# A change to a kernel

A Trainium2 kernel in Tile for eight cores. Each change is traced through the code before it is run; then its result is given, and at the end why.

## The reference

~~~python
import numpy as np
import jax
import jax.numpy as jnp
def _softmax(x, axis=-1):
    return jax.nn.softmax(x, axis=axis)
def _gelu(x):
    return jax.nn.gelu(x, approximate=True)
def _silu(x):
    return jax.nn.silu(x)
def _sigmoid(x):
    return jax.nn.sigmoid(x)
def _layernorm(x, axis=-1, eps=1e-05):
    m = jnp.mean(x, axis=axis, keepdims=True)
    v = jnp.var(x, axis=axis, keepdims=True)
    return (x - m) / jnp.sqrt(v + eps)
def _scatter_add(tgt, idx, src, axis=0):
    return tgt.at[idx].add(src)
def _segment_sum(src, seg, n):
    return jax.ops.segment_sum(src, seg, n)
kernel_name = 'mk_adj_resnorm_d4_adj_r2_fe28ea'
def setup_float32(seed: int=0):
    np.random.seed(seed)
    _w = jnp.asarray
    def _rec_inputs():
        import jax
        import jax.numpy as jnp
        _gk = jax.random.key(0)
        x = -0.0005207 + 1.001 * jax.random.normal(jax.random.fold_in(_gk, 1), (16, 512, 64), jnp.float32)
        _w = (1.0 + jnp.arange(512, dtype=jnp.float32)) ** (-0.5)
        _w = _w / _w.mean()
        _pij = jnp.clip(0.03125 * _w[:, None] * _w[None, :], 0.0, 1.0)
        _a = jax.random.uniform(jax.random.fold_in(_gk, 2), (16, 512, 512)) < _pij
        _a = jnp.logical_or(_a, jnp.eye(512, dtype=bool))
        _af = _a.astype(jnp.float32)
        _af = _af * jax.random.uniform(jax.random.fold_in(_gk, 3), (16, 512, 512), jnp.float32, 0.05, 1)
        adj = _af
        return (x, adj)
    x, adj = _rec_inputs()
    def _L0_gnn_setup():
        import jax, jax.numpy as jnp
        import numpy as np
        key = jax.random.key(0)
        k1, k2 = jax.random.split(key)
        B, N, D = (8, 2048, 64)
        x = jax.random.normal(k1, (B, N, D), dtype=jnp.float32)
        A = jax.random.uniform(k2, (B, N, N), dtype=jnp.float32)
        return {'x': x, 'A': A}
    _L0_gnn_all = _L0_gnn_setup()
    _L0_gnn_in = {k: v for k, v in _L0_gnn_all.items() if k in ()}
    del _L0_gnn_all
    def _L1_gnn_setup():
        import jax, jax.numpy as jnp
        import numpy as np
        B, N, F_IN, F_OUT = (32, 1024, 64, 64)
        key = jax.random.key(0)
        k1, k2, k3 = jax.random.split(key, 3)
        vertices = jax.random.normal(k1, (B, N, F_IN), dtype=jnp.float32)
        g_mat = jax.random.uniform(k2, (B, N, N), dtype=jnp.float32)
        W = jax.random.normal(k3, (F_OUT, F_IN), dtype=jnp.float32) * (1.0 / np.sqrt(F_IN))
        return {'vertices': vertices, 'g_mat': g_mat, 'W': W}
    _L1_gnn_all = _L1_gnn_setup()
    _L1_gnn_in = {k: v for k, v in _L1_gnn_all.items() if k in ('W',)}
    del _L1_gnn_all
    def _L2_gnn_setup():
        import jax, jax.numpy as jnp
        import numpy as np
        K_ORDERS = 4
        def _cheb_forward(inputs, graph, weight, bias):
            B, N, C = inputs.shape
            eye = jnp.eye(N, dtype=graph.dtype)
            d = jnp.sum(graph, axis=-1) ** (-0.5)
            L = eye[None] - d[:, :, None] * graph * d[:, None, :]
            polys = [jnp.broadcast_to(eye, (B, N, N)), L]
            for _ in range(2, K_ORDERS):
                polys.append(2.0 * jnp.matmul(L, polys[-1]) - polys[-2])
            mul_L = jnp.stack(polys[:K_ORDERS], axis=0)
            prop = jnp.einsum('kbnm,bmc->kbnc', mul_L, inputs)
            out = jnp.einsum('kbnc,kcd->bnd', prop, weight[:, 0])
            return out + bias
        key = jax.random.key(0)
        k1, k2, k3 = jax.random.split(key, 3)
        B, N, C, D = (8, 512, 64, 64)
        inputs = jax.random.normal(k1, (B, N, C), dtype=jnp.float32)
        graph = jax.random.uniform(k2, (B, N, N), dtype=jnp.float32)
        weight = jax.random.normal(k3, (K_ORDERS, 1, C, D), dtype=jnp.float32) * (2.0 / (C + D)) ** 0.5
        bias = jnp.zeros((1, 1, D), dtype=jnp.float32)
        return {'inputs': inputs, 'graph': graph, 'weight': weight, 'bias': bias}
    _L2_gnn_all = _L2_gnn_setup()
    _L2_gnn_in = {k: v for k, v in _L2_gnn_all.items() if k in ('weight', 'bias')}
    del _L2_gnn_all
    def _L3_gnn_setup():
        import jax, jax.numpy as jnp
        import numpy as np
        B, L, F = (8, 2048, 64)
        key = jax.random.key(0)
        k1, k2, k3, k4 = jax.random.split(key, 4)
        text = jax.random.normal(k1, (B, L, F), dtype=jnp.float32)
        adj = jax.random.uniform(k2, (B, L, L), dtype=jnp.float32)
        weight = jax.random.normal(k3, (F, F), dtype=jnp.float32) * (1.0 / np.sqrt(F))
        bias = jax.random.normal(k4, (F,), dtype=jnp.float32) * 0.01
        return {'text': text, 'adj': adj, 'weight': weight, 'bias': bias}
    _L3_gnn_all = _L3_gnn_setup()
    _L3_gnn_in = {k: v for k, v in _L3_gnn_all.items() if k in ('weight', 'bias')}
    del _L3_gnn_all
    return {'x': x, 'adj': adj, 'L1_gnn_W': _L1_gnn_in['W'], 'L2_gnn_weight': _L2_gnn_in['weight'], 'L2_gnn_bias': _L2_gnn_in['bias'], 'L3_gnn_weight': _L3_gnn_in['weight'], 'L3_gnn_bias': _L3_gnn_in['bias']}
def reference_float32(x, adj, L1_gnn_W, L2_gnn_weight, L2_gnn_bias, L3_gnn_weight, L3_gnn_bias):
    import jax
    import jax.numpy as jnp
    def _L0_gnn_ref(x, A):
        import jax, jax.numpy as jnp
        import numpy as np
        deg = jnp.clip(jnp.sum(A, axis=2, keepdims=True), 1.0, None)
        A_norm = A / deg
        messages = jnp.matmul(A_norm, x)
        return messages
    def _L1_gnn_ref(vertices, g_mat, W):
        import jax, jax.numpy as jnp
        import numpy as np
        B, N, F_IN, F_OUT = (32, 1024, 64, 64)
        agg = jnp.einsum('bnm,bmf->bnf', g_mat, vertices)
        out = jnp.einsum('bnf,of->bno', agg, W)
        return out
    def _L2_gnn_ref(inputs, graph, weight, bias):
        import jax, jax.numpy as jnp
        import numpy as np
        K_ORDERS = 4
        def _cheb_forward(inputs, graph, weight, bias):
            B, N, C = inputs.shape
            eye = jnp.eye(N, dtype=graph.dtype)
            d = jnp.sum(graph, axis=-1) ** (-0.5)
            L = eye[None] - d[:, :, None] * graph * d[:, None, :]
            polys = [jnp.broadcast_to(eye, (B, N, N)), L]
            for _ in range(2, K_ORDERS):
                polys.append(2.0 * jnp.matmul(L, polys[-1]) - polys[-2])
            mul_L = jnp.stack(polys[:K_ORDERS], axis=0)
            prop = jnp.einsum('kbnm,bmc->kbnc', mul_L, inputs)
            out = jnp.einsum('kbnc,kcd->bnd', prop, weight[:, 0])
            return out + bias
        return _cheb_forward(inputs, graph, weight, bias)
    def _L3_gnn_ref(text, adj, weight, bias):
        import jax, jax.numpy as jnp
        import numpy as np
        B, L, F = (8, 2048, 64)
        hidden = jnp.einsum('blf,fo->blo', text, weight)
        out = jnp.einsum('bij,bjo->bio', adj, hidden)
        return out + bias
    x = _layernorm(x + _L0_gnn_ref(x, adj), axis=-1)
    x = _layernorm(x + _L1_gnn_ref(x, adj, L1_gnn_W), axis=-1)
    x = _layernorm(x + _L2_gnn_ref(x, adj, L2_gnn_weight, L2_gnn_bias), axis=-1)
    x = _layernorm(x + _L3_gnn_ref(x, adj, L3_gnn_weight, L3_gnn_bias), axis=-1)
    return x
_drawn_inputs = setup_float32
def setup_float32(seed=0):
    import zlib
    import numpy as np
    out = dict(_drawn_inputs(seed))
    spreads = {'L2_gnn_bias': (0.0, 0.1)}
    factors = {'L3_gnn_bias': 8.0}
    for name, (base, spread) in spreads.items():
        noise = np.random.default_rng([zlib.crc32(name.encode()), seed]).standard_normal(out[name].shape)
        drawn = base * np.exp(spread * noise) if base else spread * noise
        out[name] = jnp.asarray(drawn.astype(out[name].dtype))
    for name, factor in factors.items():
        out[name] = (out[name] * factor).astype(out[name].dtype)
    return out
def setup_inputs():
    return {k: jnp.asarray(v).astype(jnp.bfloat16) for k, v in setup_float32(0).items()}
def reference(**inputs):
    out = reference_float32(**{k: v.astype(jnp.float32) for k, v in inputs.items()})
    return jax.tree.map(lambda v: v.astype(jnp.bfloat16), out)
~~~

## The kernel

This version passes the check below.

~~~python
import itertools
import concourse.tile as tile
from concourse import bass, mybir
from concourse.libnrt import PhysicalAddress, logical_to_physical_core_id
from concourse.masks import make_identity
from concourse.replica_groups import get_dma_mask_from_physical
BF = mybir.dt.bfloat16
F32 = mybir.dt.float32
ACTF = mybir.ActivationFunctionType
ALU = mybir.AluOpType
AX = mybir.AxisListType
SHARD = ("core_a", "core_b", "hbm")
P = 128
EPS = 1e-5
BETA = 0.5
CE = (32.0 * EPS) ** 0.5
ORDER = """
xt0 xte0/A xt1 xte1/V t001 te001/V w1a w1ae/V t000 t010 te000/V w1b dg00/A dc00/V xd00/G w1be t011 t101 t100 te010/V
xh00 xh11 te101/V te100/V te011/V xh01 dg01/A nd0/G t111 xh10 t110 xhe00/A dg10/P xhe01/A l000 dr0 te110/V dge10
dc01/G l0x00 te111/A xd01/V xhe11/A sd0 dg11/P l001 xhe10/A l0x01 dc10/V sq000/A dv0 dge11 rt000/A b3r l010 xd10/V
l0x10 dc11/G d20/V l011 xd11/A l0x11 sq001/V nd1/G rc000 rt001/V v1a ml000/V rc001 ml001/V n10p n10a bd0 sq010/A
rt010/A v1ae sq011/V rc010 rt011/A ml010/V rc011 n10b sq10a/A rt100/A ml011/A n11p v1b sq10b/V r3 rc100 rt101/V n11a
rc101 sm00 m100/V sm01 m101/V n11b v1be/A sd1 b2s h10p dv1 sq11a/A rt110/A h10b h10a sq11b/V v1ce rt111/V v2 nb1
rc110 he101/A he100/V sm10 rc111 sm11 m111/A hg01 h20p h20a h20b z0p0 m110/V he200/V h11p dr1 d21/G h11b h11a h30p
v2e/A he201/V h30a tw00 he110/V he111/A bd1 hg11 he300/V h30b he301/V tw01 twe01/V h21p h21a twe00/A h21b z0p1 tz00
tz01 he211/A tze01/A ya00 he210/V h31p tze00/V yb00 sq200/A rt200/A h31b he311/V tw11 h31a ya01 twe11/A yb01 tw10
he310/V tz11 twe10/A sq201/V tz10 rt201/A rc200 tze11/V ya11 tze10/V ya10 yb11 rc201 ml200/A ml201/V yb10 nb0
sq211/A n30p rt211/A sq210/V rt210/V rc210 ml210/A n30b rc211 n30a sq30b/V sq30a/V rt301/V rt300/V n31p ml211/V n31b
rc301 rc300 m301/A m300/V sq31b/V n31a sq31a/V rt311/V rt310/A rc311 rc310 m310/V m311/A
"""
BANKS = """
w1:6 w1b:6 cw3:6 u:0 v:1 xt0:7 xh00:3 t000:7 t010:4 xh01:2 t001:5 t011:5 dp00:0 dp01:0 y000:2 y200:3 y001:4 y201:2
y10a:2 y10b:1 y30a:7 y30b:4 h10a:2 h10b:7 h20a:7 h20b:3 h30a:7 h30b:5 tw00:3 tz00:5 tw01:2 tz01:2 xt1:6 xh10:7
t100:6 t110:0 xh11:4 t101:7 t111:1 dp10:6 dp11:0 y010:0 y210:5 y011:7 y211:1 y11a:4 y11b:5 y31a:0 y31b:6 h11a:4
h11b:2 h21a:4 h21b:1 h31a:7 h31b:4 tw10:5 tz10:7 tw11:1 tz11:4
"""
def input_shard_spec():
    return {"x": (SHARD, None, None), "adj": (SHARD, None, None)}
def route(arm):
    first = arm.logical - arm.logical % 8
    phys = [logical_to_physical_core_id(first + r, arm.node_id_4) for r in range(8)]
    incs = [get_dma_mask_from_physical(p, phys[0]).bit_count() for p in phys]
    return arm.logical % 8, PhysicalAddress.from_phys(phys[0], node_id=arm.node_id_4), incs
def bc(ap, n):
    return ap.unsqueeze(2).to_broadcast([ap.shape[0], ap.shape[1], n])
def kernel(tc: tile.TileContext, ins: dict, outs: list) -> None:
    nc = tc.nc
    x, adj = ins["x"], ins["adj"]
    out = outs[0]
    cnt = itertools.count()
    with tc.tile_pool(name="sb", bufs=1) as sb, \
         tc.tile_pool(name="ps", bufs=1, space=bass.MemoryType.PSUM) as ps:
        bank = dict(w.split(":") for w in BANKS.split())
        def pm(shape, name, dt=F32):
            return ps.tile(shape, dt, tag="k" + bank[name], bufs=1, name=name)
        def st(shape, dt, name):
            return sb.tile(shape, dt, name=name)
        V, A, G, T = nc.vector, nc.scalar, nc.gpsimd, nc.tensor
        def mm(out, lhsT, rhs, start, stop):
            return T.matmul(out, lhsT=lhsT, rhs=rhs, start=start, stop=stop, skip_group_check=True)
        every = [st([P, 8, 256], BF, f"every{b}") for b in range(2)]
        mine = [st([P, 4, 64], BF, "mine0"), every[1][:, 0, :].rearrange("p (j c) -> p j c", j=4)]
        order = {mybir.EngineType.PE, mybir.EngineType.Activation, mybir.EngineType.DVE, mybir.EngineType.Pool, mybir.EngineType.SP}
        with tc.collective(replica_groups=[list(range(8))], shared_outs=[every[0][:], every[1][:]], sems=5) as cc, \
             tc.manual_schedule(engines=order):
            xn = st([P, 2, 256], BF, "xn")
            w1 = st([P, 128], BF, "w1")
            adjn = [[st([P, 2, 512], BF, f"adjn{b}{h}") for h in range(2)] for b in range(2)]
            def load_adj(b, h):
                av = adj[b].rearrange("(p j) m -> p j m", j=4)
                nc.sync.dma_start(out=adjn[b][h][:], in_=av[:, 2 * h:2 * h + 2, :])
            nc.sync.dma_start(out=xn[:], in_=x.rearrange("b (p j) c -> p b (j c)", j=4))
            load_adj(0, 0)
            nc.sync.dma_start(out=w1[:64, :64], in_=ins["L1_gnn_W"][:, :])
            load_adj(0, 1)
            load_adj(1, 0)
            load_adj(1, 1)
            w3 = st([P, 64], BF, "w3")
            nc.sync.dma_start(out=w3[:64, :], in_=ins["L3_gnn_weight"][:, :])
            w2 = st([P, 5, 64], BF, "w2")
            nc.sync.dma_start(out=w2[:64, 0:4, :], in_=ins["L2_gnn_weight"].rearrange("k o c d -> c (k o) d"))
            b2 = st([64, 1], BF, "b2")
            nc.sync.dma_start(out=b2[:], in_=ins["L2_gnn_bias"].rearrange("a b d -> d (a b)"))
            b3 = st([64, 1], BF, "b3")
            nc.sync.dma_start(out=b3[:], in_=ins["L3_gnn_bias"].rearrange("(d o) -> d o", o=1))
            ones = st([P, 256], BF, "ones")
            V.memset(ones[:], 1.0)
            one = st([P, 1], F32, "one")
            V.memset(one[:], 1.0)
            warm = st([P, 1], F32, "warm")
            A.activation(warm[:], one[:], ACTF.Sqrt)
            hx1 = [st([P, 4, 130], BF, f"hx1{b}") for b in range(2)]
            hx3 = [st([P, 4, 130], BF, f"hx3{b}") for b in range(2)]
            for b in range(2):
                for t in (hx1[b], hx3[b]):
                    V.memset(t[:, :, 128:129], CE)
                    V.memset(t[:, :, 129:130], -CE)
            u = st([P, 4, 64], BF, "u")
            b3r = st([P, 128], BF, "b3r")
            r1w = st([P, 2, 128], BF, "r1w")
            r3 = st([P, 128], BF, "r3")
            V.memset(r1w[:, :, 64:], 0.0)
            V.memset(w1[64:, :], 0.0)
            V.memset(w1[:64, 64:], 0.0)
            V.memset(r3[64:, :], 0.0)
            ident = st([P, P], BF, "ident")
            make_identity(nc, ident[:])
            half = st([P, 2], F32, "half")
            vh = st([P, 2, 130], BF, "vh")
            xh = [st([P, 4, 130], BF, f"xh{b}") for b in range(2)]
            for t, v in ((half[:64, 0:1], 1.0), (half[:64, 1:2], 0.0), (half[64:, 0:1], 0.0), (half[64:, 1:2], 1.0),
                         (xh[0][:, :, 128:129], CE), (xh[0][:, :, 129:130], -CE), (xh[1][:, :, 128:129], CE), (xh[1][:, :, 129:130], -CE),
                         (vh[64:, 0, 128:130], 0.0), (vh[:64, 0, 128:129], CE / (64 * BETA)), (vh[:64, 0, 129:130], -CE / (64 * BETA)),
                         (w3[64:, :], 0.0), (w2[64:, :, :], 0.0), (w2[:64, 4, :], 0.0), (u[64:, :, :], 0.0), (b3r[64:, :], 0.0)):
                G.memset(t, v)
            cen = st([P, 2, 64], BF, "cen")
            V.tensor_scalar(cen[:], ident[:, :64].unsqueeze(1).to_broadcast([P, 2, 64]), 1.0 / 64, None, op0=ALU.subtract)
            for q in range(2):
                rows = slice(64 * q, 64 * q + 64)
                V.tensor_scalar(r1w[rows, q, 64:], ident[rows, rows], 1.0 / 64, None, op0=ALU.subtract)
            V.tensor_scalar(r3[:64, 64:], ident[:64, :64], 1.0 / 64, None, op0=ALU.subtract)
            mult = st([P, 3, 64], BF, "mult")
            V.tensor_scalar(mult[:, 0, :], ident[:, :64], 1.0 / 64, -1.0, op0=ALU.subtract, op1=ALU.mult)
            V.tensor_scalar(mult[:, 1, :], ident[:, :64], 2.0, None, op0=ALU.mult)
            V.tensor_scalar(mult[:, 2, :], ident[:, :64], 4.0, None, op0=ALU.mult)
            junk = ps.tile([P, 256], F32, tag="k0", bufs=1, name="junk")
            def fill(n):
                for _ in range(n):
                    T.matmul(junk[:], lhsT=ones[:, :128], rhs=ones[:], start=True, stop=True)
            S = [dict() for _ in range(2)]
            L = {}
            at = [st([P, 4, 512], BF, f"at{b}") for b in range(2)]
            sq = [st([P, 66], BF, f"sq{i}") for i in range(4)]
            sqi = itertools.count()
            wide = st([P, 512], BF, "wide")
            step = {}
            w1p = st([P, 64], BF, "w1p")
            w3m = st([64, 1], F32, "w3m")
            w3j = st([64, 64], BF, "w3j")
            b2s = st([64, 1], F32, "b2s")
            def on(name, *args):
                def put(f):
                    step[name] = lambda *eng: f(*args, *eng)
                    return f
                return put
            copy = {"V": V.tensor_copy, "A": A.copy}
            def scale_cols(e, out, in_, sc):
                if e == "V":
                    V.tensor_tensor(out, in_, bc(sc, in_.shape[2]), op=ALU.mult)
                else:
                    for j in range(in_.shape[1]):
                        A.mul(out[:, j, :], in_[:, j, :], sc[:, j:j + 1])
            def blk(b, k, j):
                return at[b][:, k, j * 128:(j + 1) * 128]
            def square(e, y, mv):
                if e == "A":
                    for i in range(2):
                        A.activation(sq[next(sqi) % 4][:], y[:, i, :], ACTF.Square, accum_out=mv[:, 3 * i + 2:3 * i + 3])
                else:
                    V.bn_stats(mv, y.rearrange("p j c -> p c j"))
            @on("w1a")
            def _():
                L["w1"] = pm([P, 64], "w1")
                mm(L["w1"][:], w1[:], cen[:, 0, :], True, True)
            @on("w1ae")
            def _(e):
                copy[e](w1p[:], L["w1"][:])
            @on("w1b")
            def _():
                L["w1b"] = pm([P, 64], "w1b")
                mm(L["w1b"][:], cen[:], w1p[:], True, True)
            @on("w1be")
            def _():
                V.tensor_tensor(r1w[:, :, :64], L["w1b"][:].unsqueeze(1).to_broadcast([P, 2, 64]), bc(half[:], 64), op=ALU.mult)
            @on("v1a")
            def _():
                t = L["cw3"] = pm([P, 64], "cw3")
                mm(t[:], cen[:], w3[:], True, True)
            @on("v1b")
            def _():
                t = L["u"] = pm([P, 4, 64], "u")
                w = [w2[:, k:k + 2, :] for k in range(4)]
                eye, neg, two, four = ident[:, :64], mult[:, 0, :], mult[:, 1, :], mult[:, 2, :]
                sums = (((w[0], cen[:, 0, :]), (w[2], neg), (ident[:], cen[:, 0, :])), ((w[3], eye),),
                        ((w[1], eye), (w[2], two), (w[3], eye)), ((w[2], eye), (w[3], four)))
                for k, terms in enumerate(sums):
                    for i, (l, r) in enumerate(terms):
                        mm(t[:, k, :], l, r, k == 0 and i == 0, i == len(terms) - 1)
            @on("v1ae")
            def _():
                A.activation(w3j[:], L["cw3"][:64, :], ACTF.Copy, scale=1.0 / 64, accum_out=w3m[:])
            @on("v1be")
            def _(e):
                copy[e](u[:64, 1:, :], L["u"][:64, 1:, :])
            @on("v1ce")
            def _():
                V.tensor_scalar(u[:64, 0, :], L["u"][:64, 0, :], b2s[:, 0:1], None, op0=ALU.add)
            @on("b2s")
            def _():
                G.tensor_scalar(b2s[:], b2[:], 1.0 / (64 * BETA), None, op0=ALU.mult)
            @on("r3")
            def _():
                V.tensor_scalar(r3[:64, :64], L["cw3"][:64, :], w3m[:, 0:1], None, op0=ALU.subtract)
            @on("v2")
            def _():
                t = L["v"] = pm([P, 2, 128], "v")
                for k in range(2):
                    mm(t[:, k, :], u[:, 2 * k:2 * k + 2, :], r3[:], k == 0, True)
            @on("v2e")
            def _(e):
                copy[e](vh[:, :, 0:128], L["v"][:])
            @on("b3r")
            def _():
                G.tensor_copy(b3r[:64, :], b3[:].to_broadcast([64, 128]))
            def rsqrt(s, n, name, h):
                ss, rt, sc = s["mv" + n][:, h, 2:6:3], s["rt" + n][:, 2 * h:2 * h + 2], s["s" + n][:, 2 * h:2 * h + 2]
                first = {}
                @on("rt" + name)
                def _(e):
                    first["e"] = e
                    if e == "A":
                        A.activation(rt, ss, ACTF.Sqrt, scale=1.0 / 64)
                    else:
                        V.reciprocal(rt, ss)
                @on("rc" + name)
                def _():
                    if first["e"] == "A":
                        V.reciprocal(sc, rt)
                    else:
                        A.activation(sc, rt, ACTF.Sqrt, scale=64.0)
            for b in range(2):
                s = S[b]
                for n in ("deg", "degc", "ndeg", "nrdeg", "nrdeg2", "sd", "d", "bd"):
                    s[n] = st([P, 4], F32, f"{n}{b}")
                for n in "0123":
                    for m in ("rt", "s"):
                        s[m + n] = st([P, 4], F32, f"{m}{n}{b}")
                    s["mv" + n] = st([P, 2, 6], F32, f"mv{n}{b}")
                s["xt"] = st([P, 256], BF, f"xt{b}")
                s["xh"] = xh[b]
                s["dg"] = st([P, 4, 128], BF, f"dg{b}")
                s["z0"] = st([P, 4, 64], BF, f"z0{b}")
                s["zz"] = st([P, 4, 128], BF, f"zz{b}")
                s["zw"] = st([P, 4, 128], BF, f"zw{b}")
                s["t1"] = st([P, 512], BF, f"t1{b}")
                s["t2"] = st([P, 512], BF, f"t2{b}")
                @on(f"xt{b}", b, s)
                def _(b, s):
                    s["xtp"] = pm([P, 256], f"xt{b}", BF)
                    for q in range(2):
                        T.transpose(s["xtp"][:, q * 128:(q + 1) * 128], xn[:, b, q * 128:(q + 1) * 128], ident[:])
                @on(f"xte{b}", b, s)
                def _(b, s, e):
                    copy[e](s["xt"][:], s["xtp"][:])
                for q in range(2):
                    @on(f"xh{b}{q}", b, s, q)
                    def _(b, s, q):
                        t = s["xhp", q] = pm([P, 2, 128], f"xh{b}{q}")
                        mm(t[:], s["xt"][:, q * 128:(q + 1) * 128], r1w[:], True, True)
                    @on(f"xhe{b}{q}", s, q)
                    def _(s, q, e):
                        copy[e](s["xh"][:, 2 * q:2 * q + 2, 0:128], s["xhp", q][:])
                    for h in range(2):
                        @on(f"t{b}{h}{q}", b, s, h, q)
                        def _(b, s, h, q):
                            tb = s["tp", h, q] = pm([P, 2, 256], f"t{b}{h}{q}", BF)
                            for k in range(2):
                                for j in range(2):
                                    T.transpose(tb[:, k, j * 128:(j + 1) * 128],
                                                adjn[b][h][:, j, bass.DynSlice(2 * q + k, 128, 4)], ident[:])
                        @on(f"te{b}{h}{q}", b, s, h, q)
                        def _(b, s, h, q, e):
                            copy[e](at[b][:, 2 * q:2 * q + 2, h * 256:h * 256 + 256], s["tp", h, q][:])
                for h in range(2):
                    hs = slice(2 * h, 2 * h + 2)
                    @on(f"dg{b}{h}", b, s, h, hs)
                    def _(b, s, h, hs, e):
                        if e == "P":
                            dp = s["dp", h] = pm([P, 2], f"dp{b}{h}")
                            for j in range(2):
                                for k in range(4):
                                    mm(dp[:, j:j + 1], blk(b, k, 2 * h + j), ones[:, 0:1], j == 0 and k == 0, k == 3)
                        else:
                            for j in range(2):
                                A.activation(wide[:], adjn[b][h][:, j, :], ACTF.Copy, accum_out=s["deg"][:, 2 * h + j:2 * h + j + 1])
                    @on(f"dge{b}{h}", s, h, hs)
                    def _(s, h, hs):
                        V.tensor_copy(s["deg"][:, hs], s["dp", h][:])
                    @on(f"dc{b}{h}", s, hs)
                    def _(s, hs, e):
                        {"V": V, "G": G}[e].tensor_scalar(s["degc"][:, hs], s["deg"][:, hs], 1.0, None, op0=ALU.max)
                    @on(f"xd{b}{h}", s, h)
                    def _(s, h, e):
                        for j in (2 * h, 2 * h + 1):
                            if e == "A":
                                A.mul(s["dg"][:, j, :], ident[:], s["degc"][:, j:j + 1])
                            else:
                                {"V": V, "G": G}[e].tensor_scalar(s["dg"][:, j, :], ident[:], s["degc"][:, j:j + 1], None, op0=ALU.mult)
                @on(f"nd{b}", s)
                def _(s, e):
                    {"V": V, "G": G}[e].tensor_scalar(s["ndeg"][:], s["deg"][:], -1.0, None, op0=ALU.mult)
                @on(f"dr{b}", s)
                def _(s):
                    V.reciprocal(s["nrdeg"][:], s["ndeg"][:])
                @on(f"d2{b}", s)
                def _(s, e):
                    {"V": V, "G": G}[e].tensor_scalar(s["nrdeg2"][:], s["nrdeg"][:], 2.0, None, op0=ALU.mult)
                @on(f"sd{b}", s)
                def _(s):
                    A.activation(s["sd"][:], s["deg"][:], ACTF.Sqrt)
                @on(f"dv{b}", s)
                def _(s):
                    V.reciprocal(s["d"][:], s["sd"][:])
                @on(f"bd{b}", s)
                def _(s):
                    G.tensor_scalar(s["bd"][:], s["d"][:], BETA, None, op0=ALU.mult)
                for h in range(2):
                    @on(f"sm{b}{h}", s, slice(2 * h, 2 * h + 2))
                    def _(s, hs):
                        V.tensor_tensor(s["s1"][:, hs], s["s1"][:, hs], s["d"][:, hs], op=ALU.mult)
                for h in range(2):
                    hs = slice(2 * h, 2 * h + 2)
                    @on(f"l0{b}{h}", b, s, h)
                    def _(b, s, h):
                        y = s["y0", h] = pm([P, 2, 130], f"y0{b}{h}")
                        for j in range(2):
                            for k in range(4):
                                mm(y[:, j, 0:128], blk(b, k, 2 * h + j), s["xh"][:, k, 0:128], j == 0 and k == 0, False)
                    @on(f"l0x{b}{h}", s, h)
                    def _(s, h):
                        for j in range(2):
                            mm(s["y0", h][:, j, :], s["dg"][:, 2 * h + j, :], s["xh"][:, 2 * h + j, :], False, True)
                    @on(f"ya{b}{h}", b, s, h)
                    def _(b, s, h):
                        y = s["y2", h] = pm([P, 2, 130], f"y2{b}{h}")
                        for j in range(2):
                            l = s["t2"][:, (2 * h + j) * 128:(2 * h + j + 1) * 128]
                            mm(y[:, j, 0:128], l, vh[:, 1, 0:128], j == 0, False)
                    @on(f"yb{b}{h}", s, h)
                    def _(s, h):
                        for j in range(2):
                            l = s["t1"][:, (2 * h + j) * 128:(2 * h + j + 1) * 128]
                            mm(s["y2", h][:, j, :], l, vh[:, 0, :], False, True)
                    for n, hx in (("0", hx1[b]), ("2", hx3[b])):
                        @on(f"sq{n}{b}{h}", s, n, h)
                        def _(s, n, h, e):
                            square(e, s["y" + n, h][:, :, 64:130], s["mv" + n][:, h, :])
                        rsqrt(s, n, f"{n}{b}{h}", h)
                        @on(f"ml{n}{b}{h}", s, n, h, hs, hx)
                        def _(s, n, h, hs, hx, e):
                            scale_cols(e, hx[:, hs, 0:128], s["y" + n, h][:, :, 0:128], s["s" + n][:, hs])
                @on(f"nb{b}", b, s)
                def _(b, s):
                    s["y3"] = [pm([P, 2, 66], f"y3{b}{i}") for i in "ab"]
                    for y in s["y3"]:
                        mm(y[:, :, 0:64], b3r[:], cen[:], True, False)
                for n, hx in (("1", hx1[b]), ("3", hx3[b])):
                    @on(f"n{n}{b}p", b, s, n, hx)
                    def _(b, s, n, hx):
                        if n == "1":
                            s["y1"] = [pm([P, 2, 66], f"y{n}{b}{i}") for i in "ab"]
                        y = s["y" + n]
                        for j in range(4):
                            for k in range(2):
                                mm(y[j // 2][:, j % 2, 0:64], blk(b, k, j), hx[:, k, 0:64], n == "1" and j % 2 == 0 and k == 0, False)
                    for h in range(2):
                        hs = slice(2 * h, 2 * h + 2)
                        @on(f"n{n}{b}{'ab'[h]}", b, s, n, hx, h)
                        def _(b, s, n, hx, h):
                            y = s["y" + n][h]
                            for j in range(2):
                                for k in (2, 3):
                                    mm(y[:, j, 0:64], blk(b, k, 2 * h + j), hx[:, k, 0:64], False, False)
                                mm(y[:, j, :], ident[:], hx[:, 2 * h + j, 64:130], False, True)
                        @on(f"sq{n}{b}{'ab'[h]}", s, n, h)
                        def _(s, n, h, e):
                            square(e, s["y" + n][h][:], s["mv" + n][:, h, :])
                        rsqrt(s, n, f"{n}{b}{h}", h)
                        @on(f"m{n}{b}{h}", b, s, n, h, hs)
                        def _(b, s, n, h, hs, e):
                            dst = s["z0"] if n == "1" else mine[b]
                            scale_cols(e, dst[:, hs, :], s["y" + n][h][:, :, 0:64], s["s" + n][:, hs])
                @on(f"z0p{b}", s)
                def _(s):
                    G.tensor_tensor(s["zz"][:, :, 0:64], s["z0"][:], bc(s["bd"][:], 64), op=ALU.add)
                for i in (1, 2, 3):
                    src = (s["z0"][:], s["zw"][:, :, 0:64], s["zw"][:, :, 64:128])[i - 1]
                    dst = (s["zw"][:, :, 0:64], s["zw"][:, :, 64:128], s["zz"][:, :, 64:128])[i - 1]
                    @on(f"h{i}{b}p", b, s, i, src)
                    def _(b, s, i, src):
                        y = s["hp", i] = [pm([P, 2, 64], f"h{i}{b}{q}") for q in "ab"]
                        for j in range(4):
                            for k in range(2):
                                mm(y[j // 2][:, j % 2, :], blk(b, k, j), src[:, k, :], j % 2 == 0 and k == 0, False)
                    for h in range(2):
                        @on(f"h{i}{b}{'ab'[h]}", b, s, i, src, h)
                        def _(b, s, i, src, h):
                            for j in range(2):
                                for k in (2, 3):
                                    mm(s["hp", i][h][:, j, :], blk(b, k, 2 * h + j), src[:, k, :], False, k == 3)
                        @on(f"he{i}{b}{h}", s, i, dst, h)
                        def _(s, i, dst, h, e):
                            hs = slice(2 * h, 2 * h + 2)
                            if i > 1:
                                scale_cols(e, dst[:, hs, :], s["hp", i][h][:], s["nrdeg2"][:, hs])
                            elif e == "A":
                                t = s["mz", h] = st([P, 2, 64], F32, f"mz{next(cnt)}")
                                scale_cols(e, t[:], s["hp", i][h][:], s["nrdeg"][:, hs])
                            else:
                                for j in (2 * h, 2 * h + 1):
                                    V.scalar_tensor_tensor(dst[:, j, :], s["hp", i][h][:, j % 2, :], s["nrdeg"][:, j:j + 1], s["z0"][:, j, :], op0=ALU.mult, op1=ALU.add)
                        if i == 1:
                            @on(f"hg{b}{h}", s, dst, h)
                            def _(s, dst, h):
                                hs = slice(2 * h, 2 * h + 2)
                                G.tensor_tensor(dst[:, hs, :], s["mz", h][:], s["z0"][:, hs, :], op=ALU.add)
                for n, src, dst in (("z", s["zz"], s["t1"]), ("w", s["zw"], s["t2"])):
                    for h in range(2):
                        @on(f"t{n}{b}{h}", b, s, n, h, src)
                        def _(b, s, n, h, src):
                            p = s["tp" + n, h] = pm([P, 256], f"t{n}{b}{h}", BF)
                            for j in range(2):
                                T.transpose(p[:, j * 128:(j + 1) * 128], src[:, 2 * h + j, :], ident[:])
                        @on(f"t{n}e{b}{h}", s, n, h, dst)
                        def _(s, n, h, dst, e):
                            copy[e](dst[:, h * 256:h * 256 + 256], s["tp" + n, h][:])
            fill(9)
            for name in ORDER.split():
                n, *e = name.split("/")
                step[n](*e)
            ov = out.rearrange("(r b) (p j) c -> b p r (j c)", b=2, j=4)
            own = [mine[b][:, :, :].rearrange("p j c -> p (j c)") for b in range(2)]
            nc.sync.dma_start(out=ov[0][:, 0, :], in_=own[0])
            groups = [[slice(1, 4), slice(4, 8)], [slice(1, 3), slice(3, 5), slice(5, 8)]]
            sems = [cc.sems[:2], cc.sems[2:]]
            for arm in tc.SwitchCoreId([mybir.EngineType.Pool, mybir.EngineType.SP]):
                rank, home, incs = route(arm)
                for b in range(2):
                    for g, rs in enumerate(groups[b]):
                        if rs.start <= rank < rs.stop:
                            cc.remote_dma(every[b][:, rank, :], own[b], remote_sem=sems[b][g], pid=home.pnc, routing_id=home.rid,
                                          dma_engine_mask=get_dma_mask_from_physical(arm.pa.phys, home.phys))
                if rank == 0:
                    cc.wait_entry_barrier(synchronizes=[every[0][:], every[1][:]])
                    for b in range(2):
                        for g, rs in enumerate(groups[b]):
                            cc.wait_inc(sems[b][g], sum(incs[rs]), acquire=[every[b][:, rs, :]])
                            if b == 1 and g == 0:
                                rs = slice(0, rs.stop)
                            nc.sync.dma_start(out=ov[b][:, rs, :], in_=every[b][:, rs, :])
~~~

## The check

Each version is built for the chip and then run in the instruction-level simulator with its race detector on. The run must end, and the outputs must be finite and agree with the reference within bounds. A version can fail by a data race, a semaphore race, a deadlock, NaN or inf, wrong values, a read of memory that it has not written, or a refusal by the build. The simulator fills memory that was never written with NaN and refuses most reads of bytes that still belong to an earlier tile. Tile gives a tile its slot at its first write; tiles of one tag take their slots in the order in which the code first writes them, while other ready work may be reordered; a deadlock over slots is found when the kernel is built. The race detector takes semaphore waits and drains, with what follows from them, as order. Queue order serves between TensorE's matmuls and transposes, except in the row-tile case below; on another engine it does not order a compute instruction's write after an earlier compute instruction's read, whatever the distance. It also counts as data races, when nothing orders them, two engines on one PSUM bank and 32-partition quadrant, reads included; two matmuls from different row tiles of one tiling mode into one bank and quadrant; and two Pool instructions in which different Q7 cores both read or both write the same 16 partitions, the cores being counted from each operand's start partition. A wait on an engine's compute instruction covers its earlier compute instructions. Most reads of SBUF or PSUM bytes last written under another tensor's name are refused, padding included.

## Change 1, to the kernel above

~~~diff
--- before.py
+++ after.py
@@ -15,24 +15,24 @@
 BETA = 0.5
 CE = (32.0 * EPS) ** 0.5
 ORDER = """
-xt0 xte0/A xt1 xte1/V t001 te001/V w1a w1ae/V t000 t010 te000/V w1b dg00/A dc00/V xd00/G w1be t011 t101 t100 te010/V
-xh00 xh11 te101/V te100/V te011/V xh01 dg01/A nd0/G t111 xh10 t110 xhe00/A dg10/P xhe01/A l000 dr0 te110/V dge10
-dc01/G l0x00 te111/A xd01/V xhe11/A sd0 dg11/P l001 xhe10/A l0x01 dc10/V sq000/A dv0 dge11 rt000/A b3r l010 xd10/V
-l0x10 dc11/G d20/V l011 xd11/A l0x11 sq001/V nd1/G rc000 rt001/V v1a ml000/V rc001 ml001/V n10p n10a bd0 sq010/A
-rt010/A v1ae sq011/V rc010 rt011/A ml010/V rc011 n10b sq10a/A rt100/A ml011/A n11p v1b sq10b/V r3 rc100 rt101/V n11a
-rc101 sm00 m100/V sm01 m101/V n11b v1be/A sd1 b2s h10p dv1 sq11a/A rt110/A h10b h10a sq11b/V v1ce rt111/V v2 nb1
-rc110 he101/A he100/V sm10 rc111 sm11 m111/A hg01 h20p h20a h20b z0p0 m110/V he200/V h11p dr1 d21/G h11b h11a h30p
-v2e/A he201/V h30a tw00 he110/V he111/A bd1 hg11 he300/V h30b he301/V tw01 twe01/V h21p h21a twe00/A h21b z0p1 tz00
-tz01 he211/A tze01/A ya00 he210/V h31p tze00/V yb00 sq200/A rt200/A h31b he311/V tw11 h31a ya01 twe11/A yb01 tw10
-he310/V tz11 twe10/A sq201/V tz10 rt201/A rc200 tze11/V ya11 tze10/V ya10 yb11 rc201 ml200/A ml201/V yb10 nb0
-sq211/A n30p rt211/A sq210/V rt210/V rc210 ml210/A n30b rc211 n30a sq30b/V sq30a/V rt301/V rt300/V n31p ml211/V n31b
-rc301 rc300 m301/A m300/V sq31b/V n31a sq31a/V rt311/V rt310/A rc311 rc310 m310/V m311/A
+xt0 xte0/V xt1 t001 w1a t000 te001/V w1ae/V te000/V t011 dg00/A w1b xte1/V t010 w1be te011/V t100 te010/V dc00/G
+xh00 xh01 t101 t111 xh11 xhe00/V t110 dg01/A xhe01/A l000 xd00/G l0x00 dc01/V te111/V te110/V te100/V xd01/G sq000/V
+te101/V dg10/A xh10 xhe11/A dg11/P xhe10/A dc10/G dge11 l001 l0x01 xd10/V rt000/A sq001/A v1a rt001/A dc11/G l010
+rc000 l0x10 dr0 xd11/V rc001 ml000/A sq010/V ml001/V sd0 rt010/A rc010 dv0 l011 l0x11 sq011/A rt011/A ml010/V n10p
+rc011 n10a n10b sq10b/V sd1 sq10a/A ml011/V b3r v1b rt100/A rc100 rt101/A rc101 sm00 sm01 m100/V v1be/A m101/V n11p
+dv1 v1ae n11b n11a sq11b/A h10p sq11a/V rt111/V r3 rt110/V h10b he101/A hg01 h10a rc110 he100/V sm10 v2 h20p rc111
+sm11 m110/V h20a m111/V h20b dr1 he200/V h11p h11b he201/A bd0 z0p0 h11a he111/A tw00 v2e/A twe00/A hg11 h30p h30a
+tw01 he110/V he300/V h30b he301/A h21p h21a he210/V bd1 tz00 h21b ya00 he211/V tze00/A tz01 h31p z0p1 h31a twe01/V
+yb00 tze01/A he310/V h31b he311/V tw10 twe10/V ya01 yb01 sq201/V sq200/A tz10 tw11 rt200/A rc200 tz11 rt201/V
+tze10/A ya10 yb10 tze11/A twe11/V ya11 rc201 yb11 ml200/V sq210/V sq211/V ml201/A rt210/V rc210 nb0 n30p rt211/V
+rc211 n30a ml210/A n30b sq30a/V sq30b/V rt301/A rt300/V rc300 ml211/V m300/A nb1 n31p n31a n31b rc301 m301/V sq31a/V
+sq31b/V rt311/V rt310/A rc310 rc311 m310/V m311/V
 """
 BANKS = """
-w1:6 w1b:6 cw3:6 u:0 v:1 xt0:7 xh00:3 t000:7 t010:4 xh01:2 t001:5 t011:5 dp00:0 dp01:0 y000:2 y200:3 y001:4 y201:2
-y10a:2 y10b:1 y30a:7 y30b:4 h10a:2 h10b:7 h20a:7 h20b:3 h30a:7 h30b:5 tw00:3 tz00:5 tw01:2 tz01:2 xt1:6 xh10:7
-t100:6 t110:0 xh11:4 t101:7 t111:1 dp10:6 dp11:0 y010:0 y210:5 y011:7 y211:1 y11a:4 y11b:5 y31a:0 y31b:6 h11a:4
-h11b:2 h21a:4 h21b:1 h31a:7 h31b:4 tw10:5 tz10:7 tw11:1 tz11:4
+w1:7 w1b:7 cw3:5 u:1 v:6 xt0:7 xh00:7 t000:4 t010:5 xh01:4 t001:5 t011:3 dp00:0 dp01:0 y000:7 y200:7 y001:1 y201:5
+y10a:3 y10b:6 y30a:0 y30b:1 h10a:1 h10b:4 h20a:4 h20b:5 h30a:7 h30b:3 tw00:4 tz00:4 tw01:5 tz01:3 xt1:6 xh10:3
+t100:6 t110:1 xh11:5 t101:2 t111:3 dp10:0 dp11:4 y010:2 y210:3 y011:4 y211:6 y11a:2 y11b:7 y31a:5 y31b:7 h11a:2
+h11b:1 h21a:2 h21b:1 h31a:6 h31b:0 tw10:3 tz10:6 tw11:1 tz11:0
 """
 def input_shard_spec():
     return {"x": (SHARD, None, None), "adj": (SHARD, None, None)}
@@ -79,8 +79,8 @@
             nc.sync.dma_start(out=w3[:64, :], in_=ins["L3_gnn_weight"][:, :])
             w2 = st([P, 5, 64], BF, "w2")
             nc.sync.dma_start(out=w2[:64, 0:4, :], in_=ins["L2_gnn_weight"].rearrange("k o c d -> c (k o) d"))
-            b2 = st([64, 1], BF, "b2")
-            nc.sync.dma_start(out=b2[:], in_=ins["L2_gnn_bias"].rearrange("a b d -> d (a b)"))
+            b2 = st([P, 128], BF, "b2")
+            nc.sync.dma_start(out=b2[0:1, :64], in_=ins["L2_gnn_bias"].rearrange("a b d -> (a b) d"))
             b3 = st([64, 1], BF, "b3")
             nc.sync.dma_start(out=b3[:], in_=ins["L3_gnn_bias"].rearrange("(d o) -> d o", o=1))
             ones = st([P, 256], BF, "ones")
@@ -103,6 +103,9 @@
             V.memset(w1[64:, :], 0.0)
             V.memset(w1[:64, 64:], 0.0)
             V.memset(r3[64:, :], 0.0)
+            V.memset(b2[:], 0.0)
+            shift = st([P, 64], BF, "shift")
+            V.memset(shift[:], 1.0 / (64 * BETA))
             ident = st([P, P], BF, "ident")
             make_identity(nc, ident[:])
             half = st([P, 2], F32, "half")
@@ -119,10 +122,11 @@
                 rows = slice(64 * q, 64 * q + 64)
                 V.tensor_scalar(r1w[rows, q, 64:], ident[rows, rows], 1.0 / 64, None, op0=ALU.subtract)
             V.tensor_scalar(r3[:64, 64:], ident[:64, :64], 1.0 / 64, None, op0=ALU.subtract)
-            mult = st([P, 3, 64], BF, "mult")
-            V.tensor_scalar(mult[:, 0, :], ident[:, :64], 1.0 / 64, -1.0, op0=ALU.subtract, op1=ALU.mult)
-            V.tensor_scalar(mult[:, 1, :], ident[:, :64], 2.0, None, op0=ALU.mult)
-            V.tensor_scalar(mult[:, 2, :], ident[:, :64], 4.0, None, op0=ALU.mult)
+            neg = st([P, 64], BF, "neg")
+            V.tensor_scalar(neg[:], ident[:, :64], 1.0 / 64, -1.0, op0=ALU.subtract, op1=ALU.mult)
+            times = {c: st([P, 64], BF, f"times{i}") for i, c in enumerate((-1, -2, 2, 8, -4))}
+            for c, t in times.items():
+                V.tensor_scalar(t[:], ident[:, :64], float(c), None, op0=ALU.mult)
             junk = ps.tile([P, 256], F32, tag="k0", bufs=1, name="junk")
             def fill(n):
                 for _ in range(n):
@@ -137,7 +141,6 @@
             w1p = st([P, 64], BF, "w1p")
             w3m = st([64, 1], F32, "w3m")
             w3j = st([64, 64], BF, "w3j")
-            b2s = st([64, 1], F32, "b2s")
             def on(name, *args):
                 def put(f):
                     step[name] = lambda *eng: f(*args, *eng)
@@ -180,9 +183,8 @@
             def _():
                 t = L["u"] = pm([P, 4, 64], "u")
                 w = [w2[:, k:k + 2, :] for k in range(4)]
-                eye, neg, two, four = ident[:, :64], mult[:, 0, :], mult[:, 1, :], mult[:, 2, :]
-                sums = (((w[0], cen[:, 0, :]), (w[2], neg), (ident[:], cen[:, 0, :])), ((w[3], eye),),
-                        ((w[1], eye), (w[2], two), (w[3], eye)), ((w[2], eye), (w[3], four)))
+                sums = (((w[0], cen[:, 0, :]), (w[2], neg[:]), (ident[:], cen[:, 0, :]), (b2[:], shift[:])), ((w[3], times[-4][:]),),
+                        ((w[1], times[-1][:]), (w[2], times[-2][:]), (w[3], times[-1][:])), ((w[2], times[2][:]), (w[3], times[8][:])))
                 for k, terms in enumerate(sums):
                     for i, (l, r) in enumerate(terms):
                         mm(t[:, k, :], l, r, k == 0 and i == 0, i == len(terms) - 1)
@@ -191,13 +193,7 @@
                 A.activation(w3j[:], L["cw3"][:64, :], ACTF.Copy, scale=1.0 / 64, accum_out=w3m[:])
             @on("v1be")
             def _(e):
-                copy[e](u[:64, 1:, :], L["u"][:64, 1:, :])
-            @on("v1ce")
-            def _():
-                V.tensor_scalar(u[:64, 0, :], L["u"][:64, 0, :], b2s[:, 0:1], None, op0=ALU.add)
-            @on("b2s")
-            def _():
-                G.tensor_scalar(b2s[:], b2[:], 1.0 / (64 * BETA), None, op0=ALU.mult)
+                copy[e](u[:64, :, :], L["u"][:64, :, :])
             @on("r3")
             def _():
                 V.tensor_scalar(r3[:64, :64], L["cw3"][:64, :], w3m[:, 0:1], None, op0=ALU.subtract)
@@ -230,7 +226,7 @@
                         A.activation(sc, rt, ACTF.Sqrt, scale=64.0)
             for b in range(2):
                 s = S[b]
-                for n in ("deg", "degc", "ndeg", "nrdeg", "nrdeg2", "sd", "d", "bd"):
+                for n in ("deg", "degc", "rdeg", "sd", "d", "bd"):
                     s[n] = st([P, 4], F32, f"{n}{b}")
                 for n in "0123":
                     for m in ("rt", "s"):
@@ -296,15 +292,9 @@
                                 A.mul(s["dg"][:, j, :], ident[:], s["degc"][:, j:j + 1])
                             else:
                                 {"V": V, "G": G}[e].tensor_scalar(s["dg"][:, j, :], ident[:], s["degc"][:, j:j + 1], None, op0=ALU.mult)
-                @on(f"nd{b}", s)
-                def _(s, e):
-                    {"V": V, "G": G}[e].tensor_scalar(s["ndeg"][:], s["deg"][:], -1.0, None, op0=ALU.mult)
                 @on(f"dr{b}", s)
                 def _(s):
-                    V.reciprocal(s["nrdeg"][:], s["ndeg"][:])
-                @on(f"d2{b}", s)
-                def _(s, e):
-                    {"V": V, "G": G}[e].tensor_scalar(s["nrdeg2"][:], s["nrdeg"][:], 2.0, None, op0=ALU.mult)
+                    V.reciprocal(s["rdeg"][:], s["deg"][:])
                 @on(f"sd{b}", s)
                 def _(s):
                     A.activation(s["sd"][:], s["deg"][:], ACTF.Sqrt)
@@ -402,18 +392,18 @@
                         def _(s, i, dst, h, e):
                             hs = slice(2 * h, 2 * h + 2)
                             if i > 1:
-                                scale_cols(e, dst[:, hs, :], s["hp", i][h][:], s["nrdeg2"][:, hs])
+                                scale_cols(e, dst[:, hs, :], s["hp", i][h][:], s["rdeg"][:, hs])
                             elif e == "A":
                                 t = s["mz", h] = st([P, 2, 64], F32, f"mz{next(cnt)}")
-                                scale_cols(e, t[:], s["hp", i][h][:], s["nrdeg"][:, hs])
+                                scale_cols(e, t[:], s["hp", i][h][:], s["rdeg"][:, hs])
                             else:
                                 for j in (2 * h, 2 * h + 1):
-                                    V.scalar_tensor_tensor(dst[:, j, :], s["hp", i][h][:, j % 2, :], s["nrdeg"][:, j:j + 1], s["z0"][:, j, :], op0=ALU.mult, op1=ALU.add)
+                                    V.scalar_tensor_tensor(dst[:, j, :], s["hp", i][h][:, j % 2, :], s["rdeg"][:, j:j + 1], s["z0"][:, j, :], op0=ALU.mult, op1=ALU.subtract)
                         if i == 1:
                             @on(f"hg{b}{h}", s, dst, h)
                             def _(s, dst, h):
                                 hs = slice(2 * h, 2 * h + 2)
-                                G.tensor_tensor(dst[:, hs, :], s["mz", h][:], s["z0"][:, hs, :], op=ALU.add)
+                                G.tensor_tensor(dst[:, hs, :], s["mz", h][:], s["z0"][:, hs, :], op=ALU.subtract)
                 for n, src, dst in (("z", s["zz"], s["t1"]), ("w", s["zw"], s["t2"])):
                     for h in range(2):
                         @on(f"t{n}{b}{h}", b, s, n, h, src)
~~~

### Trace

1. The diff, in order.
- `ORDER`: new step sequence. `nd*`, `d2*`, `b2s`, `v1ce` and `dge10` are gone; batch 0's and `dg10`'s degrees go to ScalarE, while `dg11/P` stays.
- `BANKS`: new bank for nearly every PSUM tile, tags k0..k7, one slot each.
- `b2`: from `[64, 1]` to `[P, 128]`; its DMA now fills `b2[0:1, :64]`.
- New `V.memset(b2[:], 0.0)` and a new `shift` tile holding 1/(64·BETA) = 1/32.
- `mult` becomes `neg` plus five `times` tiles (-1, -2, 2, 8, -4).
- `v1b`: new coefficients and a bias matmul `(b2[:], shift[:])`.
- `v1be` copies all four slices of `u`; `v1ce` and `b2s` are removed.
- `ndeg`, `nrdeg`, `nrdeg2` become `rdeg`; `he*` scales by `rdeg`; `op1` and `hg` use subtract.

2. Does the sign algebra hold? Let P = D^-1 A, a = (I-P)z0.
- Before: g1 = a, g2 = -2Pa, g3 = 4P²a, with weights w1+2w2+w3, w2+4w3, w3.
- Now `he1` gives Pz0 - z0 = -a, `he2` gives -Pa and `he3` gives -P²a.
- Hence g1 = -g1', g2 = 2g2', g3 = -4g3'. The weights become -(w1+2w2+w3), 2w2+8w3, -4w3.
- The code has `times[-1]`, `times[-2]`, `times[-1]`; `times[2]`, `times[8]`; `times[-4]`. All match, and slice order (z0, g3, g1, g2) is unchanged. These constants are exact in bf16. Closed.

3. Does the subtract have the right order? `scalar_tensor_tensor(... op0=ALU.mult, op1=ALU.subtract)` gives hp·rdeg - z0. The Pool form is `mz` - `z0`. Both give -a. The operands of `hg` are SBUF only, so Pool's lack of PSUM access is respected.

4. Are the steps' inputs written before use? Positions are counted in the new `ORDER`.
- `dr0` (57) precedes `he101` (103); `dr1` (117) precedes `he111` (125).
- `deg` for batch 1 comes from `dg10/A` (39) and `dge11` (45), before `sd1` (77).
- `l000` (29) follows te001, te000, xhe00 and xhe01; `l010` (54) follows te100, te101, xhe11 and xhe10.
- `v1be` (89) and `r3` (100) precede `v2` (109); `v2e` (127) precedes `ya00` (143).
- `yb01` (159) follows `tze01` (152); `ya11` (173) follows `twe11` (172); `yb11` (175) follows `tze11` (171).
- `h20p` (110) reads zw blocks 0 and 1, written by `he100` (107); `h20a` reads blocks 2 and 3, written by `hg01` (104).
- `n31p` (197) follows `ml210` (187), and `n31a` (198) follows `ml211` (194). No step reads ahead of its writer.

5. Do lifetimes overlap within one single-slot bank tag, which could deadlock the build? First write to last read:
- k0: junk, h31b 147-155, tz11 166-171, y30a 182-195.
- k1: t110 26-34, y001 46-62, u 81-89, h10a 97-107, h11b 119-125, h21b 137-144, tw11 163-172, y30b 182-201.
- k2: t101 22-38, y010 54-71, y11a 91-113, h11a 119-133, h21a 137-139.
- k3: t011 10-16, t111 23-33, xh10 40-43, y10a 72-88, h30b 130-136, tz01 146-152, tw10 156-157, y210 169-187.
- k4: t000 6-9, xh01 21-28, dp11 42-45, y011 67-79, h10b 97-103, h20a 110-118, tw00 126-128, tz00 141-145.
- k5: t001 4-7, t010 14-18, xh11 24-41, cw3 51-100, h20b 110-121, tw01 132-150, y201 158-179, y31a from 196.
- k6: xt1 3-13, t100 17-35, y10b 72-90, v 109-127, h31a 147-153, tz10 162-168, y211 173-194.
- k7: xt0 1-2, w1 5-8, w1b 12-15, xh00 20-25, y000 29-60, y11b 91-115, h30a 130-134, y200 143-176, y31b from 196.
Every range ends before the next begins, so the printed sequence supplies a feasible order for every slot. Engines on different live tiles are in different banks, and accesses to one tile are ordered by the framework.

6. Does `start` in `u` still work? Only the first matmul (`k == 0 and i == 0`) clears the bank. Later slices use other columns whose bits are clear and overwrite, then accumulate. By the Trainium skill's PSUM page, one first flag per bank and quadrant with disjoint columns is a working idiom. The new fourth term adds to slice 0 as intended.

7. Is the bias matmul legal and initialised? `b2[:]` is bf16 [128, 128] as `lhsT`, `shift[:]` is bf16 [128, 64], and the output is [128, 64]. Row m, column c receives the sum over p of b2[p, m]/32. With the bias in row 0 and zeros elsewhere this equals the former `b2s[d]` add. Every byte of `b2` is written, so nothing here is NaN.

8. Is the bias in row 0 at that time? The writers, in code order:
- `nc.sync.dma_start(out=b2[0:1, :64], in_=ins["L2_gnn_bias"]...)`, among the loads.
- Later, after `V.memset(r3[64:, :], 0.0)`: `V.memset(b2[:], 0.0)`.
The memset covers all 128 partitions and 128 columns, row 0 columns 0..63 included. The framework tracks the write-after-write, so the memset waits for the DMA and lands second. There is no race, but the result is fixed: `b2` is all zero. No later line writes `b2`.

9. Do the neighbours share the fault? `w1` is cleared at `[64:, :]` and `[:64, 64:]`, `w3` at `[64:, :]`, `w2` at `[64:, :, :]` and `[:64, 4, :]`. All miss their DMA's bytes. Only `b2` is cleared over its loaded bytes. So `(b2[:], shift[:])` adds 0, and with `v1ce` gone the L2 bias is applied nowhere.

10. Does that matter numerically? `setup_float32` replaces the zero bias by noise with spread 0.1: `'L2_gnn_bias': (0.0, 0.1)`. Dropping it shifts each feature by about 0.1 before the third layernorm, on values of order one to two. The shift is the same at every node, so layer 3's adjacency sum, with row sums of roughly 8, adds it coherently while the node signals add at random. The final relative change is of the order of a tenth, well above bf16 rounding. The bound itself is not printed.

11. Remaining places. `v1be/A` copies PSUM to SBUF on ScalarE, legal; `u[64:]` is still cleared by Pool. SBUF growth is small. The remote sends and their waits are untouched, so no semaphore count moves.

12. Weighing. Banks, order, algebra and operand legality close. The one certain fault is the full memset of `b2` after its load, which erases the bias on every schedule. The forecast is a finite result that differs from the reference; the residual doubt is only the width of the bounds.

Verdict before the run: it gives wrong values (chance of passing: 7 in 100).

### Result

The version gave wrong values.

~~~text
AssertionError: relative error 8.012284e-02 > 2e-2
assert 0.08012284149985523 < 0.02
~~~

## Trying a fix

Step 8 found it, and step 9 its effect: `V.memset(b2[:], 0.0)` erases the loaded row, hence `8.012284e-02 > 2e-2`. The repair needs zeros first, then the load; a remainder-only memset would need a slice that starts at partition 1.

~~~diff
--- before.py
+++ after.py
@@ -81,4 +81,5 @@
             nc.sync.dma_start(out=w2[:64, 0:4, :], in_=ins["L2_gnn_weight"].rearrange("k o c d -> c (k o) d"))
             b2 = st([P, 128], BF, "b2")
+            V.memset(b2[:], 0.0)
             nc.sync.dma_start(out=b2[0:1, :64], in_=ins["L2_gnn_bias"].rearrange("a b d -> (a b) d"))
             b3 = st([64, 1], BF, "b3")
@@ -104,5 +105,4 @@
             V.memset(w1[:64, 64:], 0.0)
             V.memset(r3[64:, :], 0.0)
-            V.memset(b2[:], 0.0)
             shift = st([P, 64], BF, "shift")
             V.memset(shift[:], 1.0 / (64 * BETA))
~~~

The DMA into `b2[0:1, :64]` now waits for the memset and lands last, so `(b2[:], shift[:])` adds bias/32 in row m for every column, as `v1ce` did. The memset waits for nothing, so no cycle forms; tiles and semaphore counts stay. The remaining risk is a second numeric fault hidden by the missing bias, but the sign algebra closed in steps 2 and 3. Chance of passing: 94 in 100.

The patched version passed the check.

The pass confirms that the fill's place was the only fault the check met; it does not measure how near the bounds the output lies. The patched version was not run on a chip. The patch cures the fault and keeps all of the change. It gives up a little freedom: the `b2` load, and `b3`'s load queued behind it, now follow a Vector memset that waits for nothing.

## Why change 1 failed

Tile keeps two overlapping writes in program order, so the write that stands later in the code decides the bytes; the repair bears it out. Before the change `b2` was `[64, 1]`, filled whole by its DMA and never cleared, and `b2s` and `v1ce` carried the bias.

A chip would be harmed too: the order is enforced and the bias is zero there as well (not run).

The trace in hindsight. Steps 8 and 9 decided it, by setting the full memset against the earlier one-row load and against the partial clears of `w1`, `w2` and `w3`. Step 1 reads as if batch 0's degrees moved to ScalarE; `dg00/A` and `dg01/A` stood there before, and only `dg10` moved. Step 10 guessed a relative change "of the order of a tenth" and could not give the bound; the run gives 0.080 against 0.02, which settles that doubt. The patched version keeps the same algebra, `ORDER` and `BANKS`, so its pass agrees with steps 2 to 6 in the simulator.

To carry over. When a change widens a loaded tile and adds a zero fill, check that the fill comes before the DMA in program order or misses the DMA's bytes: automatic ordering prevents the race but keeps the wrong last writer.
